# A change to a kernel

A Trainium2 kernel in Tile. Each change is traced through the code before it is run; then its result is given, and at the end why.

## The inputs

From the reference program:

~~~python
kernel_name = 'mk_prb_d1_jaxref_r4_0970cb'
_drawn_inputs = setup_inputs
def setup_inputs(seed: int=0):
    np.random.seed(seed)
    _w = jnp.asarray
    def _L0_attn_setup():
        import jax, jax.numpy as jnp
        import numpy as np
        B, L, D = (2, 512, 256)
        H, HD = (16, 64)
        LD = 64
        key = jax.random.key(seed)
        ks = jax.random.split(key, 6)
        s = lambda fan_in: 1.0 / np.sqrt(fan_in)
        x_bld = jax.random.normal(ks[0], (B, L, D), dtype=jnp.float32)
        Wq = jax.random.normal(ks[1], (D, H, HD), dtype=jnp.float32) * s(D)
        Wkv_down = jax.random.normal(ks[2], (D, LD), dtype=jnp.float32) * s(D)
        Wk_up = jax.random.normal(ks[3], (LD, H, HD), dtype=jnp.float32) * s(LD)
        Wv_up = jax.random.normal(ks[4], (LD, H, HD), dtype=jnp.float32) * s(LD)
        Wout = jax.random.normal(ks[5], (H, HD, D), dtype=jnp.float32) * s(H * HD)
        return {'x_bld': x_bld, 'Wq': Wq, 'Wkv_down': Wkv_down, 'Wk_up': Wk_up, 'Wv_up': Wv_up, 'Wout': Wout}
    _L0_attn_in = _L0_attn_setup()
    def _L0_ffn_setup():
        import jax, jax.numpy as jnp
        import numpy as np
        D_MODEL = 256
        key = jax.random.key(seed)
        k_x, k_w, k_a1, k_a2 = jax.random.split(key, 4)
        x = jax.random.normal(k_x, (4, 512, D_MODEL), dtype=jnp.float32)
        weight = jax.random.normal(k_w, (D_MODEL, D_MODEL), dtype=jnp.float32) * 0.02
        aux_weight1 = jax.random.normal(k_a1, (D_MODEL, D_MODEL), dtype=jnp.float32) * 0.02
        aux_weight2 = jax.random.normal(k_a2, (D_MODEL, D_MODEL), dtype=jnp.float32) * 0.02
        bias = jnp.zeros((D_MODEL,), dtype=jnp.float32)
        return {'x': x, 'weight': weight, 'aux_weight1': aux_weight1, 'aux_weight2': aux_weight2, 'bias': bias}
    _L0_ffn_in = _L0_ffn_setup()
    _d = {'L0_attn_x_bld': _L0_attn_in['x_bld'], 'L0_attn_Wq': _L0_attn_in['Wq'], 'L0_attn_Wkv_down': _L0_attn_in['Wkv_down'], 'L0_attn_Wk_up': _L0_attn_in['Wk_up'], 'L0_attn_Wv_up': _L0_attn_in['Wv_up'], 'L0_attn_Wout': _L0_attn_in['Wout'], 'L0_ffn_weight': _L0_ffn_in['weight'], 'L0_ffn_aux_weight1': _L0_ffn_in['aux_weight1'], 'L0_ffn_aux_weight2': _L0_ffn_in['aux_weight2'], 'L0_ffn_bias': _L0_ffn_in['bias']}
    _x0 = _d['L0_attn_x_bld']
    _d['L0_attn_x_bld'] = jax.random.normal(jax.random.fold_in(jax.random.key(seed), 1), (8, 1024, 256), dtype=_x0.dtype)
    del _x0
    return _d
def setup_inputs(seed=0):
    import zlib
    import numpy as np
    out = dict(_drawn_inputs(seed))
    spreads = {'L0_ffn_bias': (0.0, 0.1)}
    factors = {}
    for name, (base, spread) in spreads.items():
        noise = np.random.default_rng([zlib.crc32(name.encode()), seed]).standard_normal(out[name].shape)
        drawn = base * np.exp(spread * noise) if base else spread * noise
        out[name] = jnp.asarray(drawn.astype(out[name].dtype))
    for name, factor in factors.items():
        out[name] = (out[name] * factor).astype(out[name].dtype)
    return out
~~~

## The kernel

This version passes the check below.

~~~python
import math
from contextlib import ExitStack
import concourse.bass as bass
import concourse.tile as tile
from concourse import mybir
from concourse.masks import make_identity
from concourse._compat import with_exitstack
F32 = mybir.dt.float32
FR = mybir.dt.float32r
F16 = mybir.dt.float16
BF = mybir.dt.bfloat16
I32 = mybir.dt.int32
AF = mybir.ActivationFunctionType
ALU = mybir.AluOpType
AX = mybir.AxisListType
PSUM = bass.MemoryType.PSUM
EPS = 1e-5
POOL_LO = (2, 6)
LO_MOD = 9
XB = 2
PB = 4
HB = 7
YB = 4
LEAD_Q = 2.5
LEAD_M = 1.4
LAG_HI = 0
LAG_LO = 0
LAG_PV = 3
LAG_PV0 = 3
GROUP = 1
FIN = 0.12
POST_BY = 0.6
PREP_FROM = 0.05
PREP_BY = 0.65
SHIFT = 4.0 * math.log(2.0)
@with_exitstack
def kernel_body(
    ctx: ExitStack,
    tc: tile.TileContext,
    x: bass.AP,
    wq: bass.AP,
    wdown: bass.AP,
    wkup: bass.AP,
    wvup: bass.AP,
    wout: bass.AP,
    fw: bass.AP,
    fa1: bass.AP,
    fa2: bass.AP,
    fbias: bass.AP,
    out: bass.AP,
):
    nc = tc.nc
    B, L, D = x.shape
    H = wq.shape[1]
    NP = H // 2
    NB = L // 128
    NT = L // 512
    assert D == 256 and wq.shape[2] == 64 and wdown.shape[1] == 64
    const = ctx.enter_context(tc.tile_pool(name="const", bufs=1))
    ident = const.tile([128, 128], F32, name="ident")
    make_identity(nc, ident)
    mask = const.tile([128, 512], BF, name="mask")
    nc.gpsimd.memset(mask, 0.0)
    nc.gpsimd.affine_select(
        out=mask[:, 384:512],
        in_=mask[:, 384:512],
        pattern=[[-1, 128]],
        compare_op=ALU.is_ge,
        fill=-3.0e38,
        base=0,
        channel_multiplier=1,
    )
    junk = const.tile([128, 512], BF, name="junk")
    shift = const.tile([128, 1], F32, name="shift")
    nc.gpsimd.memset(shift, SHIFT)
    GH = const.tile([128, 2, NP, 128], FR, name="GH")
    GL = const.tile([128, 2, NP, 128], FR, name="GL")
    VOH = const.tile([128, NP, 256], FR, name="VOH")
    VOL = const.tile([128, NP, 256], FR, name="VOL")
    WDH = const.tile([128, 2, 128], FR, name="WDH")
    WDL = const.tile([128, 2, 128], FR, name="WDL")
    W3H = const.tile([128, 2, 256], FR, name="W3H")
    W3L = const.tile([128, 2, 256], FR, name="W3L")
    BI = const.tile([2, 256], FR, name="BI")
    ON2 = const.tile([2, 128], FR, name="ON2")
    def dma(dst, src):
        nc.sync.dma_start(dst.bitcast(F32), src.bitcast(F32))
    def split(hi, lo, src):
        nc.scalar.copy(hi, src)
        nc.vector.tensor_tensor(lo, src, hi.bitcast(F32), ALU.subtract)
    with tc.tile_pool(name="wst", bufs=1) as ws, tc.tile_pool(
        name="wrot", bufs=2
    ) as wr, tc.tile_pool(name="wps", bufs=4, space=PSUM) as wp:
        wd = ws.tile([128, 2, 64], F32, name="wd")
        nc.sync.dma_start(wd, wdown.rearrange("(a p) c -> p a c", p=128))
        wqs = ws.tile([128, 2, H * 64], F32, name="wqs")
        nc.sync.dma_start(wqs, wq.rearrange("(a p) h k -> p a (h k)", p=128))
        wks = ws.tile([64, H * 64], F32, name="wks")
        nc.scalar.dma_start(wks, wkup.rearrange("c h k -> c (h k)"))
        wvs = ws.tile([64, H * 64], F32, name="wvs")
        nc.scalar.dma_start(wvs, wvup.rearrange("c h k -> c (h k)"))
        wos = ws.tile([128, NP, 256], F32, name="wos")
        nc.sync.dma_start(wos, wout.rearrange("(p h) k o -> (h k) p o", h=2))
        fws = ws.tile([128, 2, 256], F32, name="fws")
        nc.scalar.dma_start(fws, fw.rearrange("(a p) d -> p a d", p=128))
        a1s = ws.tile([128, 2, 256], F32, name="a1s")
        nc.scalar.dma_start(a1s, fa1.rearrange("(a p) d -> p a d", p=128))
        a2s = ws.tile([128, 2, 256], F32, name="a2s")
        nc.scalar.dma_start(a2s, fa2.rearrange("(a p) d -> p a d", p=128))
        bs = ws.tile([1, 256], F32, name="bs")
        nc.sync.dma_start(bs, fbias.rearrange("(a d) -> a d", a=1))
        pt = wp.tile([64, 256], F32, tag="wp", name="pt")
        for a in range(2):
            nc.tensor.transpose(pt[:, a * 128 : (a + 1) * 128], wd[:, a, :], ident)
        wdt = ws.tile([64, 256], F32, name="wdt")
        nc.scalar.copy(wdt, pt)
        wabs = ws.tile([64, 256], F32, name="wabs")
        nc.scalar.activation(wabs, wdt, AF.Abs)
        mx = ws.tile([64, 1], F32, name="mx")
        nc.vector.tensor_reduce(mx, wabs, AX.X, ALU.max)
        nc.vector.tensor_scalar(mx, mx, 2.0 ** -60, 2.0 ** 60, ALU.max, ALU.min)
        sg = ws.tile([64, 1], F32, name="sg")
        nc.vector.tensor_scalar(
            sg.bitcast(I32), mx.bitcast(I32), 0x7F800000, None, ALU.bitwise_and
        )
        rs = ws.tile([64, 1], F32, name="rs")
        nc.vector.tensor_scalar(
            rs.bitcast(I32), sg.bitcast(I32), -1, 254 << 23, ALU.mult, ALU.add
        )
        sk = ws.tile([64, 1], F32, name="sk")
        nc.vector.tensor_scalar(sk, sg, 0.125, None, ALU.mult)
        wdd = ws.tile([64, 256], F32, name="wdd")
        nc.vector.tensor_scalar(wdd, wdt, rs, None, ALU.mult)
        pd = wp.tile([128, 2, 64], F32, tag="wp", name="pd")
        for a in range(2):
            nc.tensor.transpose(
                pd[:, a, :], wdd[:, a * 128 : (a + 1) * 128], ident[:64, :64]
            )
        for r in range(2):
            split(WDH[:, :, r * 64 : r * 64 + 64], WDL[:, :, r * 64 : r * 64 + 64], pd)
        wksc = ws.tile([64, H * 64], F32, name="wksc")
        nc.vector.tensor_scalar(wksc, wks, sk, None, ALU.mult)
        wvsc = ws.tile([64, H * 64], F32, name="wvsc")
        nc.vector.tensor_scalar(wvsc, wvs, sg, None, ALU.mult)
        bdk = [ws.tile([128, 128], F32, name=f"bdk{i}") for i in range(2)]
        bdv = [ws.tile([128, 128], F32, name=f"bdv{i}") for i in range(2)]
        for t in bdk + bdv:
            nc.gpsimd.memset(t, 0.0)
        for p in range(NP):
            cs = slice(p * 128, (p + 1) * 128)
            pq = wp.tile([128, 256], F32, tag="wp", name="pq")
            for a in range(2):
                nc.tensor.transpose(pq[:, a * 128 : (a + 1) * 128], wqs[:, a, cs], ident)
            wqt = wr.tile([128, 256], F32, name="wqt")
            nc.scalar.copy(wqt, pq)
            pk = wp.tile([128, 128], F32, tag="wp", name="pk")
            nc.tensor.transpose(pk[:, 0:64], wksc[:, cs], ident[:64, :64])
            nc.tensor.transpose(pk[:, 64:128], wvsc[:, cs], ident[:64, :64])
            bk, bv = bdk[p % 2], bdv[p % 2]
            for r in range(2):
                rr = slice(r * 64, r * 64 + 64)
                nc.vector.tensor_copy(bk[rr, rr], pk[rr, 0:64])
                nc.vector.tensor_copy(bv[rr, rr], pk[rr, 64:128])
            pg = wp.tile([128, 2, 128], F32, tag="wp", name="pg")
            for a in range(2):
                nc.tensor.matmul(
                    pg[:, a, :], wqt[:, a * 128 : (a + 1) * 128], bk, start=True, stop=True
                )
            split(GH[:, :, p, :], GL[:, :, p, :], pg)
            pv = wp.tile([128, 256], F32, tag="wp", name="pv")
            nc.tensor.matmul(pv, bv, wos[:, p, :], start=True, stop=True)
            split(VOH[:, p, :], VOL[:, p, :], pv)
        wtt = ws.tile([128, 2, 256], F32, name="wtt")
        t1 = ws.tile([128, 2, 256], F32, name="t1")
        for a in range(2):
            pw = wp.tile([128, 256], F32, tag="wp", name="pw")
            for c in range(2):
                nc.tensor.transpose(
                    pw[:, c * 128 : (c + 1) * 128], fws[:, c, a * 128 : (a + 1) * 128], ident
                )
            nc.scalar.copy(wtt[:, a, :], pw)
        for e in range(2):
            p1 = wp.tile([128, 256], F32, tag="wp", name="p1")
            for a in range(2):
                nc.tensor.matmul(
                    p1,
                    a1s[:, a, e * 128 : (e + 1) * 128],
                    wtt[:, a, :],
                    start=(a == 0),
                    stop=(a == 1),
                )
            nc.scalar.copy(t1[:, e, :], p1)
        for c in range(2):
            p3 = wp.tile([128, 256], F32, tag="wp", name="p3")
            for e in range(2):
                nc.tensor.matmul(
                    p3,
                    t1[:, e, c * 128 : (c + 1) * 128],
                    a2s[:, e, :],
                    start=(e == 0),
                    stop=(e == 1),
                )
            split(W3H[:, c, :], W3L[:, c, :], p3)
        bhl = ws.tile([1, 256], FR, name="bhl")
        blo = ws.tile([1, 256], FR, name="blo")
        split(bhl, blo, bs)
        dma(BI[0:1, :], bhl)
        dma(BI[1:2, :], blo)
        nc.gpsimd.memset(ON2.bitcast(F32), 1.0)
    xp = ctx.enter_context(tc.tile_pool(name="xp", bufs=2))
    hp = ctx.enter_context(tc.tile_pool(name="hp", bufs=2))
    sp = ctx.enter_context(tc.tile_pool(name="sp", bufs=4))
    pp = ctx.enter_context(tc.tile_pool(name="pp", bufs=4))
    ps_s = ctx.enter_context(tc.tile_pool(name="ps_s", bufs=3, space=PSUM))
    ps_m = ctx.enter_context(tc.tile_pool(name="ps_m", bufs=2, space=PSUM))
    ps_a = ctx.enter_context(tc.tile_pool(name="ps_a", bufs=1, space=PSUM))
    ps_x = ctx.enter_context(tc.tile_pool(name="ps_x", bufs=2, space=PSUM))
    xb, xn_s, CK1, CK2, VV, XH, XL = {}, {}, {}, {}, {}, {}, {}
    HT, XT, YT, Y, MX = {}, {}, {}, {}, {}
    cnt = {"lo": 0}
    def stats(b):
        t = xp.tile([128, NB, 256], F32, tag="x", name="xb")
        xb[b] = t
        for h in range(2):
            nh = NB // 2
            nc.sync.dma_start(
                t[:, h * nh : (h + 1) * nh, :],
                x[b, h * nh * 128 : (h + 1) * nh * 128, :].rearrange(
                    "(n p) d -> p n d", p=128
                ),
            )
        for _ in range(4):
            yield
        st = sp.tile([128, NB, 6], F32, tag="bst", name="st", bufs=2)
        mv = sp.tile([128, NB, 2], F32, tag="mv", name="mv", bufs=2)
        for i in range(NB):
            nc.vector.bn_stats(st[:, i, :], t[:, i, :])
            yield
        for i in range(NB):
            nc.vector.bn_aggr(mv[:, i, :], st[:, i, :])
        yield
        v = sp.tile([128, NB], F32, tag="v", name="v", bufs=2)
        r = sp.tile([128, NB], F32, tag="r", name="r", bufs=2)
        w = sp.tile([128, NB], F32, tag="w", name="w", bufs=2)
        xn_s[b] = (mv, r)
        nc.vector.tensor_scalar(v, mv[:, :, 1], EPS, None, ALU.add)
        yield
        nc.vector.tensor_scalar(
            r.bitcast(I32), v.bitcast(I32), 1, None, ALU.arith_shift_right
        )
        yield
        nc.vector.tensor_scalar(
            r.bitcast(I32), r.bitcast(I32), -1, 0x5F3759DF, ALU.mult, ALU.add
        )
        nc.vector.tensor_scalar(v, v, -0.5, None, ALU.mult)
        yield
        for _ in range(3):
            nc.vector.tensor_tensor(w, r, r, ALU.mult)
            yield
            nc.vector.tensor_tensor(w, w, v, ALU.mult)
            yield
            nc.vector.scalar_tensor_tensor(r, w, 1.5, r, ALU.add, ALU.mult)
            yield
    NSTAT = 4 + NB + 1 + 3 + 9
    def normalize(b, T, g):
        mv, r = xn_s[b]
        xns = []
        for k in range(2):
            i = T * 4 + g * 2 + k
            xn = sp.tile([128, 256], F32, tag="xn", name="xn", bufs=4)
            nc.vector.tensor_scalar(
                xn, xb[b][:, i, :], mv[:, i, 0:1], r[:, i : i + 1], ALU.subtract, ALU.mult
            )
            xns.append(xn)
        return xns
    def prep_x(b, T, g, xns):
        if g == 0:
            XH[b, T] = hp.tile([128, 2, 512], FR, tag="xH", name="xH")
            XL[b, T] = hp.tile([128, 2, 512], FR, tag="xL", name="xL")
        xH, xL = XH[b, T], XL[b, T]
        ps = ps_x.tile([128, 2, 256], F32, tag="px", name="psx")
        for k, xn in enumerate(xns):
            for a in range(2):
                nc.tensor.transpose(
                    ps[:, a, k * 128 : (k + 1) * 128], xn[:, a * 128 : (a + 1) * 128], ident
                )
        cs = slice(g * 256, (g + 1) * 256)
        split(xH[:, :, cs], xL[:, :, cs], ps)
    def prep_c(b, T):
        if T == 0:
            CK1[b] = xp.tile([128, L], FR, tag="ck1", name="ck1")
            CK2[b] = xp.tile([65, L], FR, tag="ck2", name="ck2")
            VV[b] = xp.tile([128, NB, 130], F16, tag="vv", name="vv")
            nc.gpsimd.memset(CK2[b][64:65, :].bitcast(F32), 1.0)
            nc.gpsimd.memset(VV[b][:, :, 128:130], 1.0)
        ck1, ck2, vv = CK1[b], CK2[b], VV[b]
        xH, xL = XH[b, T], XL[b, T]
        cs = slice(T * 512, (T + 1) * 512)
        ps = ps_x.tile([128, 512], F32, tag="px", name="psc")
        n = 0
        for w_, x_ in ((WDH, xH), (WDH, xL), (WDL, xH)):
            for a in range(2):
                nc.tensor.matmul(ps, w_[:, a, :], x_[:, a, :], start=(n == 0), stop=(n == 5))
                n += 1
        nc.scalar.copy(ck2[0:64, cs], ps[0:64, :])
        nc.scalar.copy(ck1[64:128, cs], ps[64:128, :])
        nc.vector.tensor_tensor(
            ck1[0:64, cs], ps[0:64, :], ck2[0:64, cs].bitcast(F32), ALU.subtract
        )
        c32 = sp.tile([64, 512], F32, tag="c32", name="c32", bufs=1)
        nc.scalar.copy(c32, ps[0:64, :])
        yield
        pv = ps_x.tile([128, 4, 64], F32, tag="px", name="psv")
        for j in range(4):
            nc.tensor.transpose(
                pv[:, j, :], c32[:, j * 128 : (j + 1) * 128], ident[:64, :64]
            )
        js = slice(T * 4, T * 4 + 4)
        nc.scalar.copy(vv[:, js, 64:128], pv)
        nc.vector.tensor_tensor(vv[:, js, 0:64], pv, vv[:, js, 64:128], ALU.subtract)
    def ffn(b, T, ii):
        xH, xL = XH[b, T], XL[b, T]
        cs = slice(ii * 128, (ii + 1) * 128)
        ps = ps_x.tile([128, 256], F32, tag="px", name="psf")
        n = 0
        for x_, w_ in ((xH, W3H), (xL, W3H), (xH, W3L)):
            for a in range(2):
                nc.tensor.matmul(ps, x_[:, a, cs], w_[:, a, :], start=(n == 0), stop=False)
                n += 1
        nc.tensor.matmul(ps, ON2, BI, start=False, stop=True)
        th = sp.tile([128, 256], F32, tag="th", name="th", bufs=2)
        nc.scalar.activation(th, ps, AF.Tanh)
        xs = xb[b][:, T * 4 + ii, :]
        nc.gpsimd.tensor_tensor(xs, xs, th, ALU.add)
    def proj_q(b, T, p):
        xH, xL = XH[b, T], XL[b, T]
        ps = ps_x.tile([128, 512], F32, tag="px", name="psq")
        n = 0
        for w_, x_ in ((GH, xH), (GH, xL), (GL, xH)):
            for a in range(2):
                nc.tensor.matmul(
                    ps, w_[:, a, p, :], x_[:, a, :], start=(n == 0), stop=(n == 5)
                )
                n += 1
        qh = hp.tile([128, 512], FR, tag="qh", name="qh", bufs=3)
        ql = hp.tile([128, 512], FR, tag="ql", name="ql", bufs=3)
        split(qh, ql, ps)
        HT[b, T, p] = (qh, ql)
        yield
    def max_pass(b, T, p):
        qh, ql = HT[b, T, p]
        for h in range(2):
            rr = slice(h * 64, h * 64 + 64)
            xt = hp.tile([128, 512], FR, tag=f"xt{h}", name=f"xt{h}", bufs=XB)
            yt = hp.tile([65, 512], FR, tag=f"yt{h}", name=f"yt{h}", bufs=XB)
            XT[b, T, p, h] = xt
            YT[b, T, p, h] = yt
            dma(xt[0:64, :], qh[rr, :])
            dma(xt[64:128, :], qh[rr, :])
            dma(yt[0:64, :], ql[rr, :])
        Mx = sp.tile([128, 2, 4], F32, tag="mx", name="Mx", bufs=3)
        cks = (CK2[b], CK1[b])
        m0 = {}
        for ii in range(4):
            for c in range(T + 1):
                for h in range(2):
                    rr = slice(h * 64, h * 64 + 64)
                    st = qh[rr, ii * 128 : (ii + 1) * 128]
                    n = 512 if c < T else (ii + 1) * 128
                    pm = ps_m.tile([128, 512], F32, tag="pm", name="pm")
                    nc.tensor.matmul(
                        pm[:, :n], st, cks[h][rr, c * 512 : c * 512 + n], start=True, stop=True
                    )
                    if c < T:
                        m0[h] = sp.tile([128, 1], F32, tag="m0", name="m0", bufs=8)
                        nc.vector.tensor_reduce(m0[h], pm, AX.X, ALU.max)
                    else:
                        nc.vector.tensor_tensor_reduce(
                            out=junk[:, :n],
                            in0=pm[:, :n],
                            in1=mask[:, 512 - n : 512],
                            scale=1.0,
                            scalar=m0[h] if T else -3.0e38,
                            op0=ALU.add,
                            op1=ALU.max,
                            accum_out=Mx[:, h, ii : ii + 1],
                        )
                    yield
        MX[b, T, p] = Mx
    def max_finish(b, T, p):
        Mx = MX[b, T, p]
        pt = ps_x.tile([8, 128], F32, tag="px", name="psm")
        nc.tensor.transpose(pt, Mx.rearrange("p h i -> p (h i)"), ident)
        mt = sp.tile([8, 128], FR, tag="mt", name="mt", bufs=2)
        nc.scalar.activation(mt, pt, AF.Identity, bias=shift[0:8, :], scale=-1.0)
        for h in range(2):
            dma(
                YT[b, T, p, h][64:65, :].rearrange("o (i q) -> o i q", i=4),
                mt[h * 4 : h * 4 + 4, :],
            )
    def banks(T):
        j0 = 4 * T
        A, Bk = [], []
        for h, lst in ((0, A), (1, Bk)):
            for j in range(j0):
                lst.append([(h, j, 0, 512, False)])
            lst.append([(h, j0, 0, 512, True)])
            lst.append([(h, j0 + 1, 128, 384, True), (h, j0 + 3, 384, 128, True)])
        mid = [[(0, j0 + 2, 256, 256, True), (1, j0 + 2, 256, 256, True)]]
        return A + mid + Bk
    def diag_view(P, s):
        if s == 256:
            return P.rearrange("p (a c) -> p a c", a=2)[:, :, 0:128]
        return P.rearrange("p (a c) -> p a c", c=128)[:, 0:4:3, :]
    class Bank:
        pass
    def scores(unit, pieces):
        b, T, p = unit
        ck1, ck2 = CK1[b], CK2[b]
        k = Bank()
        k.unit, k.pieces = unit, pieces
        ps = ps_s.tile([128, 512], F32, tag="ps", name="pss")
        off = 0
        k.diag = []
        for (h, j, q0, n, dg) in pieces:
            ks = slice(j * 128, (j + 1) * 128)
            nc.tensor.matmul(
                ps[:, off : off + n],
                ck1[:, ks],
                XT[b, T, p, h][:, q0 : q0 + n],
                start=True,
                stop=False,
            )
            nc.tensor.matmul(
                ps[:, off : off + n],
                ck2[:, ks],
                YT[b, T, p, h][:, q0 : q0 + n],
                start=False,
                stop=True,
            )
            if dg:
                k.diag.append(off)
            off += n
        P = pp.tile([128, 512], F32, tag="P", name="P", bufs=PB)
        k.P = P
        nc.scalar.activation(P, ps, AF.Exp)
        if k.diag:
            if len(k.diag) == 1:
                v, pat = P[:, 0:128], [[1, 128]]
            else:
                v, pat = diag_view(P, k.diag[1]), [[0, 2], [1, 128]]
            nc.gpsimd.affine_select(
                out=v,
                in_=v,
                pattern=pat,
                compare_op=ALU.is_ge,
                fill=0.0,
                base=0,
                channel_multiplier=-1,
            )
        return k
    def cast_hi(k):
        k.hi = pp.tile([128, 512], F16, tag="hi", name="hi", bufs=HB)
        nc.scalar.copy(k.hi, k.P)
    def cast_lo(k):
        k.lo = pp.tile([128, 512], F16, tag="lo", name="lo", bufs=HB)
        cnt["lo"] += 1
        eng = nc.gpsimd if cnt["lo"] % LO_MOD in POOL_LO else nc.vector
        eng.tensor_tensor(k.lo, k.P, k.hi, ALU.subtract)
    accs = {}
    def weighted(k, head):
        b, T, p = k.unit
        vv = VV[b]
        off = 0
        for (h, j, q0, n, dg) in k.pieces:
            if h == head:
                if (k.unit, h) not in accs:
                    accs[k.unit, h] = [
                        ps_a.tile([128, 4, 66], F32, tag="acc", name="acc"),
                        [0] * 4,
                        0,
                    ]
                rec = accs[k.unit, h]
                acc = rec[0]
                for ii in range(q0 // 128, q0 // 128 + n // 128):
                    o = off + ii * 128 - q0
                    hi, lo = k.hi[:, o : o + 128], k.lo[:, o : o + 128]
                    f = sum(rec[1]) == 0
                    l = sum(rec[1]) == 16 * T + 9
                    nc.tensor.matmul(
                        acc[:, ii, 0:65], hi, vv[:, j, 64:129], start=f, stop=False
                    )
                    nc.tensor.matmul(
                        acc[:, ii, 0:64], hi, vv[:, j, 0:64], start=False, stop=False
                    )
                    nc.tensor.matmul(
                        acc[:, ii, 0:65], lo, vv[:, j, 64:129], start=False, stop=l
                    )
                    rec[1][ii] += 1
                    rec[2] += l
                if rec[2]:
                    if (b, T) not in Y:
                        Y[b, T] = [
                            hp.tile([128, 2, H, 65], F32, tag="y", name="y", bufs=YB)
                            for _ in range(2)
                        ]
                    for g in range(2):
                        nc.scalar.copy(
                            Y[b, T][g][:, :, 2 * p + h, :], acc[:, 2 * g : 2 * g + 2, 0:65]
                        )
                    del accs[k.unit, h]
                    cnt[b, T] = cnt.get((b, T), 0) + 1
            off += n
    def rescale(b, T, ii):
        yu = Y[b, T][ii // 2][:, ii % 2, :, :]
        rl = sp.tile([128, H, 1], F32, tag="rl", name="rl", bufs=2)
        nc.vector.reciprocal(rl, yu[:, :, 64:65])
        y = hp.tile([128, H * 64], F32, tag="yn", name="yn", bufs=1)
        nc.gpsimd.tensor_tensor(
            y.rearrange("p (h c) -> p h c", c=64),
            yu[:, :, 0:64],
            rl.to_broadcast([128, H, 64]),
            ALU.mult,
        )
        return y
    def posts(hidx):
        b, T = halves[hidx]
        y = rescale(b, T, 0)
        yield
        yield
        for ii in range(4):
            yH = hp.tile([128, NP, 128], FR, tag="yH", name="yH", bufs=1)
            yL = hp.tile([128, NP, 128], FR, tag="yL", name="yL", bufs=1)
            for g in range(0, NP, 4):
                n = min(4, NP - g)
                ps = ps_x.tile([128, 4, 128], F32, tag="px", name="psy")
                for k in range(n):
                    nc.tensor.transpose(
                        ps[:, k, :], y[:, (g + k) * 128 : (g + k + 1) * 128], ident
                    )
                split(yH[:, g : g + n, :], yL[:, g : g + n, :], ps[:, :n, :])
                yield
            if ii < 3:
                y = rescale(b, T, ii + 1)
            po = ps_x.tile([128, 256], F32, tag="px", name="pso")
            n = 0
            for p in range(NP):
                for y_, w_ in ((yH, VOH), (yL, VOH), (yH, VOL)):
                    nc.tensor.matmul(
                        po, y_[:, p, :], w_[:, p, :], start=(n == 0), stop=(n == 3 * NP - 1)
                    )
                    n += 1
                if p % 2 and p < NP - 1:
                    yield
            i = T * 4 + ii
            o = sp.tile([128, 256], F32, tag="o", name="o", bufs=2)
            nc.vector.tensor_tensor(o, po, xb[b][:, i, :], ALU.add)
            nc.sync.dma_start(out[b, i * 128 : (i + 1) * 128, :], o)
            yield
    units = [(b, T, p) for b in range(B) for T in range(NT) for p in range(NP)]
    halves = [(b, T) for b in range(B) for T in range(NT)]
    NU = len(units)
    def prep(hidx):
        b, T = halves[hidx]
        if T == 0:
            yield from stats(b)
        xs = []
        for g in range(2):
            xs.append(normalize(b, T, g))
            yield
        for g in range(2):
            prep_x(b, T, g, xs[g])
            yield
        yield from prep_c(b, T)
        yield
        for ii in range(4):
            ffn(b, T, ii)
            yield
    class Stream:
        def __init__(self, make, total, npieces, need=None):
            self.need = need
            self.make, self.total, self.npieces = make, total, npieces
            self.u, self.k, self.g = 0, 0, None
        def pos(self):
            return self.u + (self.k / self.npieces(self.u) if self.u < self.total else 0)
        def to(self, target):
            while self.u < self.total and self.pos() < target - 1e-9:
                if self.g is None:
                    if self.need:
                        self.need(self.u)
                    self.g = self.make(self.u)
                try:
                    next(self.g)
                    self.k += 1
                except StopIteration:
                    self.g = None
                    self.u += 1
                    self.k = 0
    def nmax(u):
        return 8 if units[u][1] == 0 else 16
    NPREP = lambda i: 10 + (NSTAT if halves[i][1] == 0 else 0)
    NPOST = 2 + 4 * ((NP + 3) // 4 + NP // 2)
    sprep = Stream(prep, len(halves), NPREP)
    sq = Stream(lambda u: proj_q(*units[u]), NU, lambda u: 1, lambda u: sprep.to(u // NP + 1))
    sm = Stream(lambda u: max_pass(*units[u]), NU, nmax, lambda u: sq.to(u + 1))
    spost = Stream(posts, len(halves), lambda i: NPOST)
    with tc.manual_schedule():
        sprep.to(1)
        sq.to(LEAD_Q)
        sm.to(LEAD_M)
        fifo_hi, fifo_lo, fifo_pv = [], [], []
        fin = [0]
        def finish(n):
            while fin[0] < min(n, NU):
                max_finish(*units[fin[0]])
                fin[0] += 1
        def advance(n_hi, n_lo, n_pv):
            while len(fifo_hi) > n_hi:
                k = fifo_hi.pop(0)
                cast_hi(k)
                fifo_lo.append(k)
            while len(fifo_lo) > n_lo:
                k = fifo_lo.pop(0)
                cast_lo(k)
                for h in sorted({q[0] for q in k.pieces}):
                    fifo_pv.append((k, h))
            while len(fifo_pv) > n_pv:
                weighted(*fifo_pv.pop(0))
        nb = 0
        for u in range(NU):
            hidx, p = divmod(u, NP)
            bk = banks(units[u][1])
            sm.to(u + 1)
            finish(u + 1)
            for s, pieces in enumerate(bk):
                k = scores(units[u], pieces)
                f = (s + 1) / len(bk)
                sm.to(u + f + LEAD_M)
                advance(LAG_HI, LAG_LO, 999)
                fifo_hi.append(k)
                finish(int(sm.pos() - FIN))
                sq.to(u + f + LEAD_Q)
                hf = (p + f) / NP
                if hidx and cnt.get(halves[hidx - 1], 0) == H:
                    spost.to(hidx - 1 + min(1.0, hf / POST_BY))
                if hidx + 1 < len(halves):
                    sprep.to(hidx + 1 + min(1.0, max(0.0, hf - PREP_FROM) / (PREP_BY - PREP_FROM)))
                nb += 1
                if nb % GROUP == 0:
                    advance(999, 999, LAG_PV0 if units[u][1] == 0 else LAG_PV)
        advance(0, 0, 0)
        spost.to(len(halves))
_INS = [
    "L0_attn_x_bld",
    "L0_attn_Wq",
    "L0_attn_Wkv_down",
    "L0_attn_Wk_up",
    "L0_attn_Wv_up",
    "L0_attn_Wout",
    "L0_ffn_weight",
    "L0_ffn_aux_weight1",
    "L0_ffn_aux_weight2",
    "L0_ffn_bias",
]
_OUTS = [((8, 1024, 256), "float32")]
def kernel(**inputs):
    import numpy as _np
    import concourse.bacc as _bacc
    import concourse.tile as _tile
    from concourse import mybir as _mybir
    from concourse.bass_utils import run_bass_kernel_spmd as _run
    nc = _bacc.Bacc("TRN2", target_bir_lowering=False, num_devices=1)
    arrays, args = {}, []
    for name in _INS:
        a = _np.ascontiguousarray(inputs[name])
        arrays[f"in_{name}_dram"] = a
        args.append(
            nc.dram_tensor(
                f"in_{name}_dram", a.shape, _mybir.dt.from_np(a.dtype), kind="ExternalInput"
            ).ap()
        )
    for i, (shape, dtype) in enumerate(_OUTS):
        dt = _mybir.dt.from_np(_np.dtype(dtype))
        args.append(nc.dram_tensor(f"out_{i}_dram", shape, dt, kind="ExternalOutput").ap())
    with _tile.TileContext(nc) as tc:
        kernel_body(tc, *args)
    r = _run(nc, [arrays], core_ids=[0])
    got = tuple(r.results[0][f"out_{i}_dram"] for i in range(len(_OUTS)))
    return got[0]
~~~

## The check

Each version is built for the chip and then run in the instruction-level simulator with its race detector on. The run must end, and the outputs must be finite and agree with the reference within bounds. A version can fail by a data race, a semaphore race, a deadlock, NaN or inf, wrong values, a read of memory that it has not written, or a refusal by the build. The simulator fills memory that was never written with NaN and refuses most reads of bytes that still belong to an earlier tile. Tile gives a tile its slot at its first write; tiles of one tag take their slots in the order in which the code first writes them, while other ready work may be reordered; a deadlock over slots is found when the kernel is built. The race detector takes semaphore waits and drains, with what follows from them, as order. Queue order serves between TensorE's matmuls and transposes, except in the row-tile case below; on another engine it does not order a compute instruction's write after an earlier compute instruction's read, whatever the distance. It also counts as data races, when nothing orders them, two engines on one PSUM bank and 32-partition quadrant, reads included; two matmuls from different row tiles of one tiling mode into one bank and quadrant; and two Pool instructions in which different Q7 cores both read or both write the same 16 partitions, the cores being counted from each operand's start partition. A wait on an engine's compute instruction covers its earlier compute instructions. Most reads of SBUF or PSUM bytes last written under another tensor's name are refused, padding included.

## Change 1, to the kernel above

~~~diff
--- before.py
+++ after.py
@@ -15,21 +15,22 @@
 AX = mybir.AxisListType
 PSUM = bass.MemoryType.PSUM
 EPS = 1e-5
-POOL_LO = (2, 6)
-LO_MOD = 9
+POOL_LO = 4
+LO_MOD = 10
+SB = 2
+MB = 3
 XB = 2
-PB = 4
-HB = 7
+PB = 3
+HB = 4
 YB = 4
 LEAD_Q = 2.5
 LEAD_M = 1.4
 LAG_HI = 0
 LAG_LO = 0
-LAG_PV = 3
-LAG_PV0 = 3
-GROUP = 1
+LAG_PV = 0
+LAG_PV0 = 0
 FIN = 0.12
-POST_BY = 0.6
+POST_BY = 0.95
 PREP_FROM = 0.05
 PREP_BY = 0.65
 SHIFT = 4.0 * math.log(2.0)
@@ -83,8 +84,8 @@
     W3L = const.tile([128, 2, 256], FR, name="W3L")
     BI = const.tile([2, 256], FR, name="BI")
     ON2 = const.tile([2, 128], FR, name="ON2")
-    def dma(dst, src):
-        nc.sync.dma_start(dst.bitcast(F32), src.bitcast(F32))
+    def dma(dst, src, eng=None):
+        (eng or nc.sync).dma_start(dst.bitcast(F32), src.bitcast(F32))
     def split(hi, lo, src):
         nc.scalar.copy(hi, src)
         nc.vector.tensor_tensor(lo, src, hi.bitcast(F32), ALU.subtract)
@@ -211,12 +212,12 @@
     hp = ctx.enter_context(tc.tile_pool(name="hp", bufs=2))
     sp = ctx.enter_context(tc.tile_pool(name="sp", bufs=4))
     pp = ctx.enter_context(tc.tile_pool(name="pp", bufs=4))
-    ps_s = ctx.enter_context(tc.tile_pool(name="ps_s", bufs=3, space=PSUM))
-    ps_m = ctx.enter_context(tc.tile_pool(name="ps_m", bufs=2, space=PSUM))
+    ps_s = ctx.enter_context(tc.tile_pool(name="ps_s", bufs=SB, space=PSUM))
+    ps_m = ctx.enter_context(tc.tile_pool(name="ps_m", bufs=MB, space=PSUM))
     ps_a = ctx.enter_context(tc.tile_pool(name="ps_a", bufs=1, space=PSUM))
     ps_x = ctx.enter_context(tc.tile_pool(name="ps_x", bufs=2, space=PSUM))
     xb, xn_s, CK1, CK2, VV, XH, XL = {}, {}, {}, {}, {}, {}, {}
-    HT, XT, YT, Y, MX = {}, {}, {}, {}, {}
+    HT, XT, YT, Y, MX, RL = {}, {}, {}, {}, {}, {}
     cnt = {"lo": 0}
     def stats(b):
         t = xp.tile([128, NB, 256], F32, tag="x", name="xb")
@@ -310,6 +311,8 @@
         c32 = sp.tile([64, 512], F32, tag="c32", name="c32", bufs=1)
         nc.scalar.copy(c32, ps[0:64, :])
         yield
+        yield
+        yield
         pv = ps_x.tile([128, 4, 64], F32, tag="px", name="psv")
         for j in range(4):
             nc.tensor.transpose(
@@ -347,17 +350,19 @@
         split(qh, ql, ps)
         HT[b, T, p] = (qh, ql)
         yield
+    def assemble(b, T, p):
+        qh, ql = HT[b, T, p]
+        xt = hp.tile([128, 2, 512], FR, tag="xt", name="xt", bufs=XB)
+        yt = hp.tile([65, 2, 512], FR, tag="yt", name="yt", bufs=XB)
+        XT[b, T, p] = xt
+        YT[b, T, p] = yt
+        for h in range(2):
+            rr = slice(h * 64, h * 64 + 64)
+            dma(xt[0:64, h, :], qh[rr, :])
+            dma(xt[64:128, h, :], qh[rr, :])
+            dma(yt[0:64, h, :], ql[rr, :])
     def max_pass(b, T, p):
         qh, ql = HT[b, T, p]
-        for h in range(2):
-            rr = slice(h * 64, h * 64 + 64)
-            xt = hp.tile([128, 512], FR, tag=f"xt{h}", name=f"xt{h}", bufs=XB)
-            yt = hp.tile([65, 512], FR, tag=f"yt{h}", name=f"yt{h}", bufs=XB)
-            XT[b, T, p, h] = xt
-            YT[b, T, p, h] = yt
-            dma(xt[0:64, :], qh[rr, :])
-            dma(xt[64:128, :], qh[rr, :])
-            dma(yt[0:64, :], ql[rr, :])
         Mx = sp.tile([128, 2, 4], F32, tag="mx", name="Mx", bufs=3)
         cks = (CK2[b], CK1[b])
         m0 = {}
@@ -385,7 +390,7 @@
                             op1=ALU.max,
                             accum_out=Mx[:, h, ii : ii + 1],
                         )
-                    yield
+                    yield 70 + n
         MX[b, T, p] = Mx
     def max_finish(b, T, p):
         Mx = MX[b, T, p]
@@ -395,139 +400,131 @@
         nc.scalar.activation(mt, pt, AF.Identity, bias=shift[0:8, :], scale=-1.0)
         for h in range(2):
             dma(
-                YT[b, T, p, h][64:65, :].rearrange("o (i q) -> o i q", i=4),
+                YT[b, T, p][64:65, h, :].rearrange("o (i q) -> o i q", i=4),
                 mt[h * 4 : h * 4 + 4, :],
             )
     def banks(T):
         j0 = 4 * T
-        A, Bk = [], []
-        for h, lst in ((0, A), (1, Bk)):
-            for j in range(j0):
-                lst.append([(h, j, 0, 512, False)])
-            lst.append([(h, j0, 0, 512, True)])
-            lst.append([(h, j0 + 1, 128, 384, True), (h, j0 + 3, 384, 128, True)])
-        mid = [[(0, j0 + 2, 256, 256, True), (1, j0 + 2, 256, 256, True)]]
-        return A + mid + Bk
-    def diag_view(P, s):
-        if s == 256:
-            return P.rearrange("p (a c) -> p a c", a=2)[:, :, 0:128]
-        return P.rearrange("p (a c) -> p a c", c=128)[:, 0:4:3, :]
+        full = lambda h, j: ([((h,), j, 0, 512)], ())
+        A = [full(0, j) for j in range(j0)] + [([((0,), j0, 0, 512)], (0,))]
+        Bk = [full(1, j) for j in range(j0)] + [([((1,), j0, 0, 512)], (0,))]
+        mid = [
+            ([((0, 1), j0 + 1, 128, 256)], (0, 256)),
+            ([((0, 1), j0 + 1, 384, 128), ((0, 1), j0 + 3, 384, 128)], (256, 384)),
+            ([((0, 1), j0 + 2, 256, 256)], (0, 256)),
+        ]
+        seq = A + mid + Bk
+        return [seq[i : i + 2] for i in range(0, len(seq), 2)]
     class Bank:
         pass
-    def scores(unit, pieces):
+    def scores(unit, group):
         b, T, p = unit
         ck1, ck2 = CK1[b], CK2[b]
+        xt, yt = XT[b, T, p], YT[b, T, p]
         k = Bank()
-        k.unit, k.pieces = unit, pieces
-        ps = ps_s.tile([128, 512], F32, tag="ps", name="pss")
-        off = 0
-        k.diag = []
-        for (h, j, q0, n, dg) in pieces:
-            ks = slice(j * 128, (j + 1) * 128)
-            nc.tensor.matmul(
-                ps[:, off : off + n],
-                ck1[:, ks],
-                XT[b, T, p, h][:, q0 : q0 + n],
-                start=True,
-                stop=False,
+        k.unit, k.width = unit, 512 * len(group)
+        k.blocks = []
+        k.P = pp.tile([128, 1024], F32, tag="P", name="P", bufs=PB)
+        for g, (prods, diag) in enumerate(group):
+            ps = ps_s.tile([128, 512], F32, tag="ps", name="pss")
+            off = 0
+            for hs, j, q0, n in prods:
+                ks = slice(j * 128, (j + 1) * 128)
+                m = n * len(hs)
+                if len(hs) == 1:
+                    xv, yv = xt[:, hs[0], q0 : q0 + n], yt[:, hs[0], q0 : q0 + n]
+                    dst = ps[:, off : off + n]
+                else:
+                    xv, yv = xt[:, :, q0 : q0 + n], yt[:, :, q0 : q0 + n]
+                    dst = ps[:, off : off + m].rearrange("p (h n) -> p h n", h=2)
+                nc.tensor.matmul(dst, ck1[:, ks], xv, start=True, stop=False)
+                nc.tensor.matmul(dst, ck2[:, ks], yv, start=False, stop=True)
+                for i, h in enumerate(hs):
+                    for c in range(0, n, 128):
+                        k.blocks.append((h, j, (q0 + c) // 128, g * 512 + off + i * n + c))
+                off += m
+            P = k.P[:, g * 512 : (g + 1) * 512]
+            nc.scalar.activation(P, ps, AF.Exp)
+            if diag:
+                if len(diag) == 1:
+                    v, pat = P[:, 0:128], [[1, 128]]
+                elif diag[1] - diag[0] == 256:
+                    v = P.rearrange("p (a c) -> p a c", a=2)[:, :, 0:128]
+                    pat = [[0, 2], [1, 128]]
+                else:
+                    v = P[:, 256:512].rearrange("p (a c) -> p a c", a=2)
+                    pat = [[0, 2], [1, 128]]
+                nc.gpsimd.affine_select(
+                    out=v,
+                    in_=v,
+                    pattern=pat,
+                    compare_op=ALU.is_ge,
+                    fill=0.0,
+                    base=0,
+                    channel_multiplier=-1,
+                )
+            yield k
+        return
+    def cast_hi(k):
+        k.hi = pp.tile([128, 1024], F16, tag="hi", name="hi", bufs=HB)
+        nc.scalar.copy(k.hi[:, : k.width], k.P[:, : k.width])
+    def cast_lo(k):
+        k.lo = pp.tile([128, 1024], F16, tag="lo", name="lo", bufs=HB)
+        for o in range(0, k.width, 512):
+            cnt["lo"] += 1
+        pool = cnt["lo"] % LO_MOD < POOL_LO if k.width > 512 else False
+        if pool:
+            nc.gpsimd.tensor_tensor(
+                k.lo[:, 512:1024], k.P[:, 512:1024], k.hi[:, 512:1024], ALU.subtract
             )
-            nc.tensor.matmul(
-                ps[:, off : off + n],
-                ck2[:, ks],
-                YT[b, T, p, h][:, q0 : q0 + n],
-                start=False,
-                stop=True,
-            )
-            if dg:
-                k.diag.append(off)
-            off += n
-        P = pp.tile([128, 512], F32, tag="P", name="P", bufs=PB)
-        k.P = P
-        nc.scalar.activation(P, ps, AF.Exp)
-        if k.diag:
-            if len(k.diag) == 1:
-                v, pat = P[:, 0:128], [[1, 128]]
-            else:
-                v, pat = diag_view(P, k.diag[1]), [[0, 2], [1, 128]]
-            nc.gpsimd.affine_select(
-                out=v,
-                in_=v,
-                pattern=pat,
-                compare_op=ALU.is_ge,
-                fill=0.0,
-                base=0,
-                channel_multiplier=-1,
-            )
-        return k
-    def cast_hi(k):
-        k.hi = pp.tile([128, 512], F16, tag="hi", name="hi", bufs=HB)
-        nc.scalar.copy(k.hi, k.P)
-    def cast_lo(k):
-        k.lo = pp.tile([128, 512], F16, tag="lo", name="lo", bufs=HB)
-        cnt["lo"] += 1
-        eng = nc.gpsimd if cnt["lo"] % LO_MOD in POOL_LO else nc.vector
-        eng.tensor_tensor(k.lo, k.P, k.hi, ALU.subtract)
+        w = 512 if pool else k.width
+        nc.vector.tensor_tensor(k.lo[:, :w], k.P[:, :w], k.hi[:, :w], ALU.subtract)
     accs = {}
+    fifo_done = []
     def weighted(k, head):
         b, T, p = k.unit
         vv = VV[b]
-        off = 0
-        for (h, j, q0, n, dg) in k.pieces:
-            if h == head:
-                if (k.unit, h) not in accs:
-                    accs[k.unit, h] = [
-                        ps_a.tile([128, 4, 66], F32, tag="acc", name="acc"),
-                        [0] * 4,
-                        0,
+        for h, j, ii, o in k.blocks:
+            if h != head:
+                continue
+            if (k.unit, h) not in accs:
+                accs[k.unit, h] = [ps_a.tile([128, 4, 66], F32, tag="acc", name="acc"), 0]
+            rec = accs[k.unit, h]
+            acc = rec[0]
+            hi, lo = k.hi[:, o : o + 128], k.lo[:, o : o + 128]
+            f = rec[1] == 0
+            rec[1] += 1
+            l = rec[1] == 16 * T + 10
+            nc.tensor.matmul(acc[:, ii, 0:65], hi, vv[:, j, 64:129], start=f, stop=False)
+            nc.tensor.matmul(acc[:, ii, 0:64], hi, vv[:, j, 0:64], start=False, stop=False)
+            nc.tensor.matmul(acc[:, ii, 0:65], lo, vv[:, j, 64:129], start=False, stop=l)
+            if l:
+                if (b, T) not in Y:
+                    Y[b, T] = [
+                        hp.tile([128, 2, H, 64], F32, tag="y", name="y", bufs=YB)
+                        for _ in range(2)
                     ]
-                rec = accs[k.unit, h]
-                acc = rec[0]
-                for ii in range(q0 // 128, q0 // 128 + n // 128):
-                    o = off + ii * 128 - q0
-                    hi, lo = k.hi[:, o : o + 128], k.lo[:, o : o + 128]
-                    f = sum(rec[1]) == 0
-                    l = sum(rec[1]) == 16 * T + 9
-                    nc.tensor.matmul(
-                        acc[:, ii, 0:65], hi, vv[:, j, 64:129], start=f, stop=False
+                    RL[b, T] = sp.tile([128, 4, H], F32, tag="rl", name="rl", bufs=2)
+                nc.vector.reciprocal(RL[b, T][:, :, 2 * p + h], acc[:, :, 64])
+                for g in range(2):
+                    nc.scalar.copy(
+                        Y[b, T][g][:, :, 2 * p + h, :], acc[:, 2 * g : 2 * g + 2, 0:64]
                     )
-                    nc.tensor.matmul(
-                        acc[:, ii, 0:64], hi, vv[:, j, 0:64], start=False, stop=False
-                    )
-                    nc.tensor.matmul(
-                        acc[:, ii, 0:65], lo, vv[:, j, 64:129], start=False, stop=l
-                    )
-                    rec[1][ii] += 1
-                    rec[2] += l
-                if rec[2]:
-                    if (b, T) not in Y:
-                        Y[b, T] = [
-                            hp.tile([128, 2, H, 65], F32, tag="y", name="y", bufs=YB)
-                            for _ in range(2)
-                        ]
-                    for g in range(2):
-                        nc.scalar.copy(
-                            Y[b, T][g][:, :, 2 * p + h, :], acc[:, 2 * g : 2 * g + 2, 0:65]
-                        )
-                    del accs[k.unit, h]
-                    cnt[b, T] = cnt.get((b, T), 0) + 1
-            off += n
+                del accs[k.unit, h]
+                fifo_done.append(0)
+                cnt[b, T] = cnt.get((b, T), 0) + 1
     def rescale(b, T, ii):
         yu = Y[b, T][ii // 2][:, ii % 2, :, :]
-        rl = sp.tile([128, H, 1], F32, tag="rl", name="rl", bufs=2)
-        nc.vector.reciprocal(rl, yu[:, :, 64:65])
-        y = hp.tile([128, H * 64], F32, tag="yn", name="yn", bufs=1)
+        rl = RL[b, T][:, ii, :].unsqueeze(2)
         nc.gpsimd.tensor_tensor(
-            y.rearrange("p (h c) -> p h c", c=64),
-            yu[:, :, 0:64],
-            rl.to_broadcast([128, H, 64]),
-            ALU.mult,
+            yu, yu, rl.to_broadcast([128, H, 64]), ALU.mult
         )
-        return y
+        return yu.rearrange("p h c -> p (h c)")
     def posts(hidx):
         b, T = halves[hidx]
         y = rescale(b, T, 0)
-        yield
-        yield
+        for _ in range(8):
+            yield
         for ii in range(4):
             yH = hp.tile([128, NP, 128], FR, tag="yH", name="yH", bufs=1)
             yL = hp.tile([128, NP, 128], FR, tag="yL", name="yL", bufs=1)
@@ -573,6 +570,7 @@
             yield
         yield from prep_c(b, T)
         yield
+        yield
         for ii in range(4):
             ffn(b, T, ii)
             yield
@@ -590,65 +588,85 @@
                         self.need(self.u)
                     self.g = self.make(self.u)
                 try:
-                    next(self.g)
-                    self.k += 1
+                    self.k += next(self.g) or 1
                 except StopIteration:
                     self.g = None
                     self.u += 1
                     self.k = 0
     def nmax(u):
-        return 8 if units[u][1] == 0 else 16
-    NPREP = lambda i: 10 + (NSTAT if halves[i][1] == 0 else 0)
-    NPOST = 2 + 4 * ((NP + 3) // 4 + NP // 2)
+        T = units[u][1]
+        return 2 * (4 * 70 + 1280 + 4 * T * 582)
+    NPREP = lambda i: 13 + (NSTAT if halves[i][1] == 0 else 0)
+    NPOST = 8 + 4 * ((NP + 3) // 4 + NP // 2)
     sprep = Stream(prep, len(halves), NPREP)
     sq = Stream(lambda u: proj_q(*units[u]), NU, lambda u: 1, lambda u: sprep.to(u // NP + 1))
     sm = Stream(lambda u: max_pass(*units[u]), NU, nmax, lambda u: sq.to(u + 1))
     spost = Stream(posts, len(halves), lambda i: NPOST)
+    sprep.to(1)
+    sq.to(LEAD_Q)
+    sm.to(LEAD_M)
+    fifo_hi, fifo_lo, fifo_pv = [], [], []
+    fin = [0]
+    def finish(n):
+        while fin[0] < min(n, NU):
+            max_finish(*units[fin[0]])
+            fin[0] += 1
+    def advance(n_hi, n_lo):
+        while len(fifo_hi) > n_hi:
+            k = fifo_hi.pop(0)
+            cast_hi(k)
+            fifo_lo.append(k)
+        while len(fifo_lo) > n_lo:
+            k = fifo_lo.pop(0)
+            cast_lo(k)
+            for h in sorted({q[0] for q in k.blocks}):
+                fifo_pv.append((k, h))
+    def products(n_pv):
+        done = len(fifo_done)
+        while len(fifo_pv) > n_pv and (len(fifo_done) == done or n_pv == 0):
+            i = 0
+            if accs:
+                key = next(iter(accs))
+                i = next(
+                    (i for i, (k, h) in enumerate(fifo_pv) if (k.unit, h) == key), None
+                )
+                if i is None:
+                    break
+            weighted(*fifo_pv.pop(i))
     with tc.manual_schedule():
-        sprep.to(1)
-        sq.to(LEAD_Q)
-        sm.to(LEAD_M)
-        fifo_hi, fifo_lo, fifo_pv = [], [], []
-        fin = [0]
-        def finish(n):
-            while fin[0] < min(n, NU):
-                max_finish(*units[fin[0]])
-                fin[0] += 1
-        def advance(n_hi, n_lo, n_pv):
-            while len(fifo_hi) > n_hi:
-                k = fifo_hi.pop(0)
-                cast_hi(k)
-                fifo_lo.append(k)
-            while len(fifo_lo) > n_lo:
-                k = fifo_lo.pop(0)
-                cast_lo(k)
-                for h in sorted({q[0] for q in k.pieces}):
-                    fifo_pv.append((k, h))
-            while len(fifo_pv) > n_pv:
-                weighted(*fifo_pv.pop(0))
-        nb = 0
         for u in range(NU):
             hidx, p = divmod(u, NP)
-            bk = banks(units[u][1])
+            groups = banks(units[u][1])
+            nbk = sum(len(g) for g in groups)
             sm.to(u + 1)
+            if u == 0:
+                assemble(*units[0])
             finish(u + 1)
-            for s, pieces in enumerate(bk):
-                k = scores(units[u], pieces)
-                f = (s + 1) / len(bk)
-                sm.to(u + f + LEAD_M)
-                advance(LAG_HI, LAG_LO, 999)
+            s = 0
+            for group in groups:
+                for k in scores(units[u], group):
+                    s += 1
+                    f = s / nbk
+                    sm.to(u + f + LEAD_M)
+                    advance(LAG_HI, LAG_LO)
+                    if s == 1 and u + 1 < NU:
+                        sq.to(u + 2)
+                        assemble(*units[u + 1])
+                    finish(int(sm.pos() - FIN))
+                    sq.to(u + f + LEAD_Q)
+                    hf = (p + f) / NP
+                    if hidx and cnt.get(halves[hidx - 1], 0) == H:
+                        spost.to(hidx - 1 + min(1.0, hf / POST_BY))
+                    if hidx + 1 < len(halves):
+                        sprep.to(
+                            hidx
+                            + 1
+                            + min(1.0, max(0.0, hf - PREP_FROM) / (PREP_BY - PREP_FROM))
+                        )
+                products(LAG_PV0 if units[u][1] == 0 else LAG_PV)
                 fifo_hi.append(k)
-                finish(int(sm.pos() - FIN))
-                sq.to(u + f + LEAD_Q)
-                hf = (p + f) / NP
-                if hidx and cnt.get(halves[hidx - 1], 0) == H:
-                    spost.to(hidx - 1 + min(1.0, hf / POST_BY))
-                if hidx + 1 < len(halves):
-                    sprep.to(hidx + 1 + min(1.0, max(0.0, hf - PREP_FROM) / (PREP_BY - PREP_FROM)))
-                nb += 1
-                if nb % GROUP == 0:
-                    advance(999, 999, LAG_PV0 if units[u][1] == 0 else LAG_PV)
-        advance(0, 0, 0)
+        advance(0, 0)
+        products(0)
         spost.to(len(halves))
 _INS = [
     "L0_attn_x_bld",
~~~

### Trace

1. The hunks in order.
- Constants: `SB = 2`, `MB = 3`, `PB = 3`, `HB = 4`, PV lags 0, `POST_BY = 0.95`, and a new `POOL_LO`/`LO_MOD` pair.
- `dma`: an optional engine argument.
- PSUM pools: `ps_s` becomes 2 and `ps_m` becomes 3. A dict `RL` is added.
- `prep_c` and `prep`: three more yields.
- `assemble`: new; `xt`/`yt` are merged over heads, `[128, 2, 512]` and `[65, 2, 512]`.
- `max_pass`: yields costs. `max_finish` writes `YT[...][64:65, h, :]`.
- `banks`/`scores`: groups of two banks over one 1024-wide `P`, with two-head matmuls and new diagonal views.
- Casts: 1024-wide `hi`/`lo`, with `lo` possibly split between Pool and Vector.
- `weighted`: a block list, a reciprocal straight from `acc`, and `Y` 64 wide.
- `rescale`: in place. `posts`: 8 lead yields.
- `Stream`/`nmax`/`NPREP`/`NPOST`: new counts. The prologue moves out of `manual_schedule`; `products` and the main loop are new.

2. PSUM and SBUF space. PSUM is 2 + 3 + 1 + 2 = 8 banks, the full eight. SBUF bytes per partition:
- `const`: 43,040, with `GH`, `GL`, `VOH`, `VOL` at 8,192 each.
- `xp`: x 16,384 + ck1 8,192 + ck2 8,192 + vv 4,160 = 36,928.
- `hp`: xH and xL 16,384, qh and ql 12,288, xt and yt 16,384, y 4 × 8,192 = 32,768, yH and yL 8,192; together 86,016.
- `sp`: about 12,832, with `rl` now 512.
- `pp`: P 12,288 + hi 8,192 + lo 8,192 = 28,672.

The sum is 207,488. The Trainium skill's SBUF page gives about 208 KiB usable, so about 5,300 bytes remain. The dropped `yn` (4,096) pays for most of the growth.

3. Are the stream counts exact? `prep` with T=1 yields 2 + 2 + 3 + 2 + 4 = 13, equal to `NPREP`. For T=0, `stats` adds 4 + 8 + 1 + 3 + 9 = 25 = `NSTAT`. `posts` yields 8 + 4·(2 + 3 + 1) = 32 = `NPOST`. In `max_pass` at T=0 the costs are 2·(280 + 1280) = 3120 = `nmax`. T=1 adds 8 chunks of 582, and `nmax` adds 2·4·582. A stream that stops on its last yield has already emitted its work, except that `MX[b, T, p] = Mx` follows the last yield. Can `max_finish` run before it? `int(sm.pos() - FIN)` needs position n + 0.12, past the StopIteration of unit n-1. `finish(u + 1)` follows a stream already about 1.4 ahead, and in the final units the target exceeds `NU`, which forces the StopIteration. No missing key.

4. Is `YT` present when `max_finish` writes row 64? Unit 0 is assembled before `finish(1)`. In unit u, `assemble(u+1)` runs at s == 1, before that trip's `finish`. At s = 1 with T=0 the position is at most about u + 1.6 + 0.19, so only units up to u are finished. At f = 1 it is about u + 2.4 plus a step, giving n = u + 2, hence unit u+1, already assembled. Unit u+2 would need u + 3.12. Rows 0–63 of `yt`, all 128 of `xt` and row 64 are thus written before `scores`.

5. Slots of `xt`/`yt`, two. `assemble(u+1)` takes the slots of u-1, whose last readers, `scores(u-1)`, precede unit u in code. For `qh`/`ql`, three slots: once f > 0.5, `sq.to(u + f + 2.5)` emits `proj_q(u+3)`, which takes the slot of u. The readers `max_pass(u)` and `assemble(u)` (issued in unit u-1) are both earlier. `Mx` with three slots: `max_pass(u+2)` takes that of u-1, already finished. No cycle.

6. Block coverage. T=0 groups are [A0, m1], [m2, m3], [B0]. Head 0 gets 4 + 2 + (1 + 1) + 2 = 10 blocks, matching `rec[1] == 16 * T + 10`; T=1 adds four full banks, 26. Query block 3 receives j0, j0+1 (m2), j0+2 (m3) and j0+3 (m2). Block 2 receives j0, j0+1 (m1) and j0+2. The causal set is complete.

7. Two-head layout. m1 has n = 256, so head 1 begins at 256; `off + i * n + c` yields 0, 128, 256, 384. The diagonal q=128 sits at 0 and 256, and the `a=2` view `[:, :, 0:128]` selects these. In m2 the j0+3 blocks sit at 256 and 384, matched by `P[:, 256:512]`. m3 has diagonals at 0 and 256. Each destination totals at most 512 fp32, one bank. The second `start=True` in m2 clears the bank's bits after the first pair is closed; the skill's PSUM page says bits, not data, are cleared. Values survive.

8. Could `products` deadlock on the single `acc` slot? T=0: after g2's scores k1 is cast; `(k1,0)` opens head 0, no other head-0 entry exists, break. In g3 k2 is cast; `(k2,0)` completes head 0, the reciprocal and both copies are issued, `accs` empties, then `(k1,1)` and `(k2,1)` open head 1. In the next unit's g1, `(k3,1)` adds the last 4 blocks. T=1: seven groups; head 0 ends with group 4, and only groups 3 and 4 hold head-1 work. Every new `acc` follows the old one's readers.

9. `P` and `hi`/`lo` slots. P(n) takes P(n-3), whose casts were issued in group n-2. `hi(k_n)` is written in group n+1 and replaces `hi(k_{n-4})`. The longest wait is k1's head 1, one further group, so at most about three live. The final `advance(0, 0)` and `products(0)` drain the rest. A 512-wide last group writes and reads only offsets below 512. With Pool chosen, 512:1024 and `:512` are both written, so `lo` is complete.

10. `f` opens each acc with one `start=True` over all four quadrants; later columns find clear bits and overwrite, then accumulate. `acc[:, :, 64]` is covered by the `0:65` products for all four ii. Columns 65 are not read. Is the Vector reciprocal beside the Scalar copies a bank collision? Both read one PSUM tensor, and Tile orders any same-bank pair of two engines within a tensor, so it closes.

11. In-place `rescale`: Pool reads `Y` and `RL`, both SBUF, and writes the same `yu` element for element. ii selects a distinct half-tile, so nothing is scaled twice. The 64-wide rows make `p (h c)` contiguous. `Y[h]` and `RL[h]` replace those of half h-2, whose posts reach `hidx` when hf = 1 of half h-1, with 0.95 reached before. `stats(b+1)` starts in the half after the one in which posts of `(b-1, 1)` end, so the x slot is free. `unsqueeze(2)` gives `[128, H, 1]`; the printed code does not show that method elsewhere, a small risk.

12. Prologue outside `manual_schedule`: three `proj_q` into three slots, one prep, part of the max passes. Px tiles are each consumed without needing a later px tile, and `c32` is used once. Data dependencies are still tracked, and with the slots used as above, reordering likely leaves no cycle. In the main part `po` spans yields with one px slot, while the others finish between yields in the second.

13. Weighing: no certain fault was found. The riskiest new access is head 1's held `hi`/`lo` with the single `acc`; it closes on `if i is None: break` together with the order in step 8. What remains is the space margin of about 5,300 bytes and builder acceptance of the new views. The forecast is a pass.

Verdict before the run: it passes the check (chance of passing: 86 in 100).

### Result

The version passed the check.

## Why change 1 passed

A near version deadlocked:

~~~text
DeadlockException: Deadlock detected!
Tile acc_694 (needed by I-695, InstMatmult from kernel.py::498) is waiting for a slot of tag 'acc' (without tag= or offset=, a tile's tag is its name) of pool 'ps_a' (bufs=1); all of that tag's slots are held by acc_675.
Tile xt_760 (needed by I-762, InstDMACopy from kernel.py::88) is waiting for a slot of tag 'xt' (without tag= or offset=, a tile's tag is its name) of pool 'hp' (bufs=2); all of that tag's slots are held by xt_580, xt_603.
If the tiles on a line above must be live at the same time, raise bufs= for their tag or give some of them another tag.
  line 695, in kernel: with _tile.TileContext(nc) as tc:
~~~

From that version to this one:

~~~diff
--- before.py
+++ after.py
@@ -625,5 +625,13 @@
         done = len(fifo_done)
         while len(fifo_pv) > n_pv and (len(fifo_done) == done or n_pv == 0):
-            weighted(*fifo_pv.pop(0))
+            i = 0
+            if accs:
+                key = next(iter(accs))
+                i = next(
+                    (i for i, (k, h) in enumerate(fifo_pv) if (k.unit, h) == key), None
+                )
+                if i is None:
+                    break
+            weighted(*fifo_pv.pop(i))
     with tc.manual_schedule():
         for u in range(NU):
~~~

The easiest place to break is the single `acc` slot (`ps_a`, `bufs=1`). A bank such as m1 holds blocks of both heads, so `advance` queues `(k1, 0)` and `(k1, 1)` together. At T=0, k1 gives head 0 only 4 + 2 = 6 of its 10 blocks; the other 4 are in k2, which is not yet cast.

The near version ran `weighted(*fifo_pv.pop(0))`. With both lags 0, `n_pv == 0` keeps the loop going, so `(k1, 1)` asks for a second `acc` while head 0's is open. Head 0's readers, the reciprocal and the copies, come only after its tenth block, later in the fixed order. This matches `acc_694` waiting on `acc_675`. The `xt_760` wait is likely downstream: the `scores` that would free `xt_580` stand behind the stuck matmul I-695.

The passing version takes the open key from `accs`, picks only an entry with that key, and stops on `if i is None: break`. The skipped `(k1, 1)` stays queued until `(k2, 0)` closes head 0. The rule comes from the message and the code: a new tile of a one-slot tag needs the old tile's remaining accesses to come before it in the order kept.

On a chip. No chip run of this version is shown, and a pass in the simulator leaves that open.

The trace in hindsight. The forecast was right. Step 8 decided it, by following the queue through g2, g3 and the next unit's g1. One clause in it is false: "only groups 3 and 4 hold head-1 work". At T=1 the seven groups put head-1 blocks in 3 through 7, since the B banks fill 5 to 7; only 3 and 4 hold them by the time head 0 ends. The conclusion stands. Recounted and correct: 207,488 bytes with about 5,300 left, 3120, 13, 32, 10 and 26 blocks. The pass settles the doubts left open in step 13, the space margin and acceptance of the new views, and step 11's doubt over `unsqueeze(2)`.

To carry over. When work for two accumulators is queued from shared banks and their PSUM tag has one slot, replay the queue under the fixed schedule: the open accumulator must receive its last block and its readers before anything opens the next.
